# A change to a kernel

A Trainium2 kernel in raw Bass. Each change is traced through the code before it is run; then its result is given, and at the end why.

## The inputs

From the reference program:

~~~python
kernel_name = 'mk_perceiver_d2_seqx_r4_3cf217'
~~~

The reference program's inputs, by name, type and shape:

~~~text
x: float32 [128, 32, 256]
ctx_1024: float32 [128, 257, 256]
mask_BxSxS2_ik1: int32 [128, 32, 257]
L0_xattn_Wq: float32 [256, 256]
L0_xattn_bq: float32 [256]
L0_xattn_Wk: float32 [256, 256]
L0_xattn_bk: float32 [256]
L0_xattn_Wv: float32 [256, 256]
L0_xattn_bv: float32 [256]
L0_xattn_Wo: float32 [256, 256]
L0_xattn_bo: float32 [256]
L0_attn_W_in: float32 [512, 256]
L0_attn_conv_w: float32 [256, 3]
L0_attn_W_x: float32 [96, 256]
L0_attn_W_dt: float32 [256, 64]
L0_attn_b_dt: float32 [256]
L0_attn_A_log: float32 [256, 16]
L0_attn_D_param: float32 [256]
L0_attn_W_C: float32 [256, 16]
L0_attn_W_out: float32 [256, 256]
L0_ffn_w1: float32 [1024, 256]
L0_ffn_b1: float32 [1024]
L0_ffn_w2: float32 [256, 1024]
L0_ffn_b2: float32 [256]
L1_xattn_Wq: float32 [256, 256]
L1_xattn_Wk: float32 [256, 256]
L1_xattn_Wv: float32 [256, 256]
L1_xattn_Wo: float32 [256, 256]
L1_attn_w_qkv: float32 [256, 768]
L1_attn_w_proj: float32 [256, 256]
L1_attn_b_proj: float32 [256]
L1_ffn_switch_w: float32 [256, 8]
L1_ffn_switch_b: float32 [8]
L1_ffn_w1: float32 [8, 256, 1024]
L1_ffn_b1: float32 [8, 1024]
L1_ffn_w2: float32 [8, 1024, 256]
L1_ffn_b2: float32 [8, 256]
~~~

## The kernel

This version passes the check below. Parts that the changes do not touch are left out, as marked.

~~~python
from contextlib import ExitStack
import numpy as np
import concourse.bass as bass
from concourse import mybir
F32 = mybir.dt.float32
F16 = mybir.dt.float16
F8 = mybir.dt.float8e4
BF16 = mybir.dt.bfloat16
I32 = mybir.dt.int32
U32 = mybir.dt.uint32
ALU = mybir.AluOpType
ACT = mybir.ActivationFunctionType
AX = mybir.AxisListType
P = 128
D = 256
NB, T, S2 = 128, 32, 257
TOK = NB * T
NT = TOK // P
H, DH = 16, 16
# ... lines 20 to 22 left out
WS = 64.0
PS = 4096.0
BIG = 1.0e30
def wait(eng, sem, value):
    if isinstance(value, int) and value <= 0:
        return
    eng.wait_ge(sem, value)
# ... lines 30 to 70 left out
def begin_layer(nc, name, xres, norm, spent, pairs, first=None):
    with ExitStack() as ctx:
        sp = Space(nc, ctx, name, spent)
        stage = [sp.sb(f"stage{n}", list(h.shape), F32) for n, (_, h, _, _) in enumerate(pairs)]
# ... lines 75 to 77 left out
        if first:
            x_in, con_in = [sp.sem(f"x_in{n}") for n in range(4)], sp.sem("con_in")
            statistics = TileStatistics(sp, xres, norm)
# ... lines 81 to 118 left out
class TileStatistics:
# ... lines 120 to 124 left out
    def aggregate(self, dve, g):
        dve.wait_ge(self.counted, g + 1)
        dve.bn_aggr(self.norm["mv"][:, g, :], self.norm["stats"][:, g * 6:(g + 1) * 6]).then_inc(self.aggregated, 1)
    def follow(self, dve, x_done, g):
        if g >= 1:
            dve.wait_ge(x_done, g)
            self.count(dve, g - 1)
        if g >= 2:
            self.aggregate(dve, g - 2)
    def close(self, dve, x_done):
        self.follow(dve, x_done, NT)
        self.aggregate(dve, NT - 1)
# ... lines 137 to 162 left out
def masked_attention(nc, d, xres, con, norm, spent, first):
    RG, LAST = 2, S2 - 1
    SC = 0.25 / (WS * WS)
    NK, NV, NP, NW = 4, 4, 3, 3
    with ExitStack() as ctx:
# ... lines 168 to 170 left out
        W = {k: (sb(f"w{k}h", [P, C, D], F16), sb(f"w{k}l", [P, C, D], F16)) for k in "qkvo"}
        begin_layer(nc, "x0w", xres, norm, spent, [(d[pre + "W" + k], *W[k], WS) for k in "qkvo"], first)
        def parts(name, shape, turns):
            return [(sb(f"{name}h{n}", shape, F16), sb(f"{name}l{n}", shape, F16)) for n in range(turns)]
# ... lines 175 to 194 left out
        pT = [sb(f"pT{n}", [P, 2, 512], F32) for n in range(NW)]
# ... lines 196 to 202 left out
        psS, psT = ps("psS", [P, 1024]), ps("psT", [P, 1024])
# ... lines 204 to 216 left out
        taken, pv_mm, o_part, o_ext = sem("taken"), sem("pv_mm"), sem("o_part"), sem("o_ext")
# ... lines 218 to 220 left out
        wo_mm, bo_added, x_done = sem("wo_mm"), sem("bo_added"), sem("x_done")
        statistics = TileStatistics(sp, xres, norm)
        block = ctx.enter_context(nc.Block())
        SLOTS = range(NB + 2 * GB)
# ... lines 225 to 230 left out
        def flat(t):
            return t[:].rearrange("p a b -> p (a b)")
# ... lines 233 to 325 left out
        def _(pe):
# ... lines 327 to 331 left out
            def part(pair, f):
                return (f(pair[0]), f(pair[1]))
# ... lines 334 to 345 left out
            def xnT(g):
                pe.wait_ge(norm_tile.done, g + 1)
                wait(pe, x_done, g - 2)
# ... lines 349 to 379 left out
            def output(g):
                pe.wait_ge(ob_lo, g + 1)
                wait(pe, last_done, min(g + 3, NT))
                products(psA, [part(obp, lambda o: o[:, c, :]) for c in range(C)],
                         [part(W["o"], lambda w: w[:, c, :]) for c in range(C)]).then_inc(wo_mm, 1)
# ... lines 385 to 403 left out
            def scores(b):
# ... lines 405 to 409 left out
                for c in range(C):
                    for q, k in ((0, 0), (0, 1), (1, 0)):
                        for r in range(RG):
                            rows = slice(64 * r, 64 * r + 64)
                            to = r * 512 + c * LAST
# ... lines 415 to 418 left out
            def turn(b):
# ... lines 420 to 427 left out
            def attend(b):
# ... lines 429 to 433 left out
                for kt in range(2):
                    for c in range(C):
                        to = (c * 2 + b % 2) * P
# ... lines 437 to 442 left out
                last.then_inc(pv_mm, 1)
# ... lines 444 to 467 left out
        def _(act):
            def hi_xn(g):
                act.wait_ge(xnT_mm, g + 1)
                wait(act, q_mm, g)
                act.activation(flat(xnp[0]), psA, ACT.Copy).then_inc(xn_hi, 1)
# ... lines 473 to 485 left out
            def take_v(b):
                act.wait_ge(v_mm, b + 1)
                wait(act, pv_mm, b - NV + 1)
                act.activation(flat(V[b % NV]), psV[:], ACT.Copy).then_inc(v_out, 1)
            def exps(b):
                if b % GB == 0:
                    wait(act, sums_done, b // GB - 1)
                for s in range(4):
                    act.wait_ge(s_min, 4 * b + s + 1)
                    last = act.activation(prob[b % NP][:, s, :], prob[b % NP][:, s, :], ACT.Exp, bias=nm[b % NP][:, s:s + 1],
                                          scale=-1.0, accum_out=sm[b // GB % 2][:, b % GB, s:s + 1])
                last.then_inc(exp_done, 1)
            def take_pT(b):
                act.wait_ge(t_mm, b + 1)
                wait(act, pv_mm, b - NW + 1)
                act.activation(pT[b % NW][:, 0, :], psT[:, 0:512], ACT.Copy).then_inc(pt_first, 1)
            def extract(m):
                act.wait_ge(pv_mm, 2 * m + 2)
                wait(act, ob_hi, m // 2 - 1)
                act.activation(pair_of(m), own_cols(0), ACT.Copy, scale=con["mask4"][:, 0:1]).then_inc(o_part, 1)
            def hi_ob(g):
                act.wait_ge(o_norm, g + 1)
                wait(act, ob_lo, g)
                wait(act, wo_mm, g)
                for t, done in ((ob, ob_ready), (obp[0], ob_hi)):
                    for h in range(C):
                        last = act.activation(t[:, h, :], oT[g % 2][:, h].rearrange("p j t -> p (j t)"), ACT.Identity,
                                              scale=1.0, bias=bv[:, h:h + 1])
                    last.then_inc(done, 1)
            act.wait_ge(const_in, 112)
            act.activation(lastp[0][:], last32[:], ACT.Copy).then_inc(last_hi, 1)
# ... lines 517 to 548 left out
        def _(dve):
            def lo_xn(g):
                dve.wait_ge(xn_hi, g + 1)
                dve.tensor_tensor(flat(xnp[1]), psA, flat(xnp[0]), ALU.subtract).then_inc(xn_lo, 1)
# ... lines 553 to 576 left out
            def take_pT(b):
                dve.wait_ge(t_mm, b + 1)
                wait(dve, pv_mm, b - NW + 1)
                dve.tensor_copy(pT[b % NW][:, 1, :], psT[:, 512:1024]).then_inc(pt_second, 1)
            def lo_k(b):
                dve.wait_ge(k_hi, b + 1)
                wait(dve, s_mm, b - NK + 1)
                for h in range(C):
                    last = dve.scalar_tensor_tensor(K[b % NK][1][:, h, :], psK[:, h * LAST:(h + 1) * LAST], bk[:, h:h + 1],
                                                    K[b % NK][0][:, h, :], ALU.add, ALU.subtract)
                last.then_inc(k_lo, 1)
            def extract(m):
                for h in range(1, 4):
                    dve.wait_ge(o_part, 3 * m + h)
                    last = dve.scalar_tensor_tensor(pair_of(m), own_cols(h), con["mask4"][:, h:h + 1], pair_of(m),
                                                    ALU.mult, ALU.add)
                    last.then_inc(o_part if h < 3 else o_ext, 1)
# ... lines 594 to 612 left out
            def lo_ob(g):
                dve.wait_ge(ob_ready, g + 1)
                dve.wait_ge(ob_hi, g + 1)
                dve.tensor_tensor(obp[1][:], ob[:], obp[0][:], ALU.subtract).then_inc(ob_lo, 1)
            def residual(g):
                dve.wait_ge(wo_mm, g + 1)
                dve.wait_ge(bo_added, g + 1)
                row = xres[:, g * D:(g + 1) * D]
                dve.scalar_tensor_tensor(row, psA, 1.0 / (WS * WS), row, ALU.mult, ALU.add).then_inc(x_done, 1)
            dve.wait_ge(const_in, 112)
            for t in (bq, bk, bv):
                dve.tensor_scalar(t[:], t[:], WS, None, ALU.mult).then_inc(bias_ready, 1)
            dve.wait_ge(bias_ready, 3)
            dve.wait_ge(last_hi, 1)
            dve.tensor_tensor(lastp[1][:], last32[:], lastp[0][:], ALU.subtract).then_inc(last_lo, 1)
            ln(0)
            dve.wait_ge(kx_hi, 1)
            for h in range(C):
                for r in range(RG):
                    rows = slice(64 * r, 64 * r + 64)
                    last = dve.scalar_tensor_tensor(kxp[1][rows, h, r, :], psK[rows, h * NB:(h + 1) * NB], bk[rows, h:h + 1],
                                                    kxp[0][rows, h, r, :], ALU.add, ALU.subtract)
# ... lines 635 to 642 left out
            for b in SLOTS:
                g, j = b // GB, b % GB
                batch(minima, b)
                if b % 2 == 0 and 0 <= b - 4 < NB:
                    extract((b - 4) // 2)
                if j == 0:
                    group(shares, g - 1)
                    group(residual, g - 2)
                    group(to_add, g + 1)
                if j == 2:
                    group(normalise, g - 1)
                if j == 3:
                    group(last_values, g + 1)
                if j == 2 and 0 <= g - 2 < NT:
                    statistics.follow(dve, x_done, g - 2)
                batch(take_pT, b - 1)
                if j == 1:
                    group(lo_q, g + 1)
                    group(ln, g + 2)
                batch(lo_k, b + 2)
                if j == 0:
                    group(lo_xn, g + 1)
                if j == 3:
                    group(lo_ob, g - 1)
            statistics.close(dve, x_done)
def sigmoid_attention(nc, d, xres, con, norm, spent):
    RG, LAST = 2, S2 - 1
    SC = 0.25 / (WS * WS)
    with ExitStack() as ctx:
        sp = Space(nc, ctx, "x1", spent)
        sb, ps, sem = sp.sb, sp.ps, sp.sem
        pre = "L1_xattn_"
        W = {k: (sb(f"w{k}h", [P, C, D], F16), sb(f"w{k}l", [P, C, D], F16)) for k in "qkvo"}
        begin_layer(nc, "x1w", xres, norm, spent, [(d[pre + "W" + k], *W[k], WS) for k in "qkvo"])
        def parts(name, shape, turns):
            return [(sb(f"{name}h{n}", shape, F16), sb(f"{name}l{n}", shape, F16)) for n in range(turns)]
        ctx32 = [sb(f"ctx32_{n}", [P, GB, C, LAST], F32) for n in range(2)]
        ctxp = parts("ctx", [P, GB, C, LAST], 2)
        last32 = sb("last32", [P, C, NB], F32)
        (lastp,) = parts("last", [P, C, NB], 1)
# ... lines 683 to 686 left out
        (xnp,), (qp,) = parts("xn", [P, C, P], 1), parts("q", [P, C, P], 1)
        qx = sb("qx", [P, C, P], F32)
        qbd = parts("qbd", [P, C, GB, 4, T], 2)
        K, V = parts("k", [P, C, LAST], 4), parts("v", [P, 2, D], 4)
        pT = parts("pT", [P, RG, 2, C * P], 4)
# ... lines 692 to 694 left out
        (obp,) = parts("ob", [P, C, P], 1)
# ... lines 696 to 708 left out
        s_mm, sig_done, pt_hi, pt_lo, pv_mm = (sem(k) for k in ("s_mm", "sig_done", "pt_hi", "pt_lo", "pv_mm"))
        o_part, o_ext, ob_hi, ob_lo, wo_mm, x_done = (sem(k) for k in (
            "o_part", "o_ext", "ob_hi", "ob_lo", "wo_mm", "x_done"))
        statistics = TileStatistics(sp, xres, norm)
        block = ctx.enter_context(nc.Block())
        LASTI = NT // 2 - 1
        def run(eng, body):
            for i in range(LASTI + 1):
                body(i)
        def exists(i, c, off):
            return not isinstance(i, int) or 0 <= i * 8 + c + off < NB
        def at(i, c, off):
            return i + (c + off) // 8, (c + off) % 8
        def flat(t):
            return t[:].rearrange("p a b -> p (a b)")
# ... lines 724 to 728 left out
        def _(sync):
# ... lines 730 to 739 left out
            def body(i):
                for gp in range(2):
                    if not (isinstance(i, int) and i == 0):
                        load(i, gp)
            run(sync, body)
        @block.gpsimd
        def _(pool):
            def split(i, gp, j):
# ... lines 748 to 755 left out
                pool.tensor_tensor(lo[:, j], src, hi[:, j], ALU.subtract).then_inc(ctx_split, 1)
# ... lines 757 to 781 left out
            def body(i):
                for c in range(8):
                    j = c % 4
                    if not exists(i, c - j, 4):
                        continue
                    after = (i + c // 4, 1 - c // 4)
                    split(*after, j)
                    if j == 2:
                        spread(*after)
                    if j == 3:
                        last_term(*after)
            run(pool, body)
        @block.tensor
        def _(pe):
# ... lines 796 to 800 left out
            def part(pair, f):
                return (f(pair[0]), f(pair[1]))
# ... lines 803 to 814 left out
            def xnT(i, gp):
                g = i * 2 + gp
                pe.wait_ge(norm_tile.done, g + 1)
                wait(pe, x_done, g - 2)
# ... lines 819 to 837 left out
            def output(i, gp):
# ... lines 839 to 844 left out
                products(psA, [part(obp, lambda o: o[:, c, :]) for c in range(C)],
                         [part(W["o"], lambda w: w[:, c, :]) for c in range(C)]).then_inc(wo_mm, 1)
            def turn(i, c):
# ... lines 848 to 873 left out
            def scores(i, c):
# ... lines 875 to 879 left out
                for kt in range(2):
                    for half in range(C):
                        for k, q in ((0, 0), (0, 1), (1, 0)):
                            for r in range(RG):
                                rows = slice(64 * r, 64 * r + 64)
                                to = r * 512 + kt * 256 + half * P
# ... lines 886 to 890 left out
            def attend(i, c):
# ... lines 892 to 896 left out
                for kt in range(2):
                    for half in range(C):
                        to = (half * 2 + j % 2) * P
# ... lines 900 to 907 left out
                last.then_inc(pv_mm, 1)
# ... lines 909 to 915 left out
            def body(i):
                for c in range(8):
                    scores(i, c)
                    if exists(i, c, 2):
                        keys(*at(i, c, 2))
                    turn(i, c)
                    if exists(i, c, -2):
                        attend(*at(i, c, -2))
                    if exists(i, c, 1):
                        values(*at(i, c, 1))
# ... lines 926 to 930 left out
        def _(act):
            def hi_xn(i, gp):
# ... lines 933 to 935 left out
                act.activation(flat(xnp[0]), psA, ACT.Copy).then_inc(xn_hi, 1)
            def hi_q(i, gp):
# ... lines 938 to 940 left out
                act.activation(flat(qp[0]), psA, ACT.Copy).then_inc(q_hi, 1)
            def last_probs(i, gp):
# ... lines 943 to 945 left out
                act.activation(px[gp][:], psX, ACT.Sigmoid, scale=SC).then_inc(px_sig, 1)
            def probs(i, c):
                b = i * 8 + c
                act.wait_ge(s_mm, b + 1)
                act.activation(psS[c % 2][:], psS[c % 2][:], ACT.Sigmoid, scale=SC).then_inc(sig_done, 1)
            def hi_pT(i, c):
                b = i * 8 + c
                act.wait_ge(sig_done, b + 1)
                wait(act, pv_mm, b - 3)
                act.activation(pT[c % 4][0][:].rearrange("p r k n -> p (r k n)"), psS[c % 2][:], ACT.Copy, scale=PS)\
                    .then_inc(pt_hi, 1)
            def hi_k(i, c):
# ... lines 958 to 960 left out
                act.activation(flat(K[c % 4][0]), psK[:], ACT.Copy).then_inc(k_hi, 1)
            def hi_v(i, c):
                b = i * 8 + c
                act.wait_ge(v_mm, b + 1)
                wait(act, pv_mm, b - 3)
                act.activation(flat(V[c % 4][0]), psV[:], ACT.Copy).then_inc(v_hi, 1)
            def hi_ob(i, gp):
                g = i * 2 + gp
                act.wait_ge(o_ext, (g + 1) * 2)
                wait(act, wo_mm, g)
                act.activation(flat(obp[0]), oT[gp][:].rearrange("p c j t -> p (c j t)"), ACT.Copy, scale=1.0 / PS).then_inc(ob_hi, 1)
            act.wait_ge(const_in, 32)
            act.activation(lastp[0][:], last32[:], ACT.Copy).then_inc(last_hi, 1)
# ... lines 974 to 1000 left out
        def _(dve):
# ... lines 1002 to 1020 left out
            def lo_pT(i, c):
                b = i * 8 + c
                dve.wait_ge(pt_hi, b + 1)
                wait(dve, pv_mm, b - 3)
                dve.scalar_tensor_tensor(pT[c % 4][1][:].rearrange("p r k n -> p (r k n)"), psS[c % 2][:], PS,
                                         pT[c % 4][0][:].rearrange("p r k n -> p (r k n)"), ALU.mult, ALU.subtract)\
                    .then_inc(pt_lo, 1)
# ... lines 1028 to 1037 left out
            def extract(i, c):
# ... lines 1039 to 1050 left out
            def lo_ob(i, gp):
                g = i * 2 + gp
                dve.wait_ge(ob_hi, g + 1)
                dve.scalar_tensor_tensor(flat(obp[1]), oT[gp][:].rearrange("p c j t -> p (c j t)"), 1.0 / PS, flat(obp[0]),
                                         ALU.mult, ALU.subtract)\
                    .then_inc(ob_lo, 1)
            def residual(i, gp):
                g = i * 2 + gp
                dve.wait_ge(wo_mm, g + 1)
                row = xres[:, bass.ds(g * D, D)]
                statistics.follow(dve, x_done, g)
                dve.scalar_tensor_tensor(row, psA, 1.0 / (WS * WS), row, ALU.mult, ALU.add).then_inc(x_done, 1)
# ... lines 1063 to 1094 left out
def quantized_ffn(nc, d, xres, con, norm, spent):
    SPAN, HC = 4, 8
    NI = NT // 8
    with ExitStack() as ctx:
# ... lines 1099 to 1116 left out
        h_mm, h_done, y_mm, y_done, x_done = sem("h_mm"), sem("h_done"), sem("y_mm"), sem("y_done"), sem("x_done")
        statistics = TileStatistics(sp, xres, norm)
        block = ctx.enter_context(nc.Block())
        LASTI = NI - 1
        def run(eng, body):
            for i in range(LASTI + 1):
                body(i)
# ... lines 1124 to 1165 left out
            def body(i):
                for c in range(8):
                    if ahead(i, c):
                        xnT(i, c + SPAN)
                    for k in (2 * (c % SPAN), 2 * (c % SPAN) + 1):
                        hidden(i, c, k)
                    if behind(i, c):
                        out(i, c)
# ... lines 1174 to 1195 left out
            def body(i):
                for c in range(8):
                    if ahead(i, c):
                        hi_xn(i, c + SPAN)
                    for k in (2 * (c % SPAN), 2 * (c % SPAN) + 1):
                        relu(i, c, k)
            run(act, body)
        @block.vector
        def _(dve):
# ... lines 1205 to 1216 left out
            def residual(i, c):
                n = i * 8 + (c - SPAN)
                dve.wait_ge(y_mm, n + 1)
                wait(dve, x_done, n - 1)
                dve.tensor_tensor(y16[c % 2][:], psY[c % 2][:, 0:D], b2q[:], ALU.add).then_inc(y_done, 1)
                statistics.follow(dve, x_done, n)
                dve.wait_ge(y_done, n + 1)
                row = xres[:, bass.ds(n * D, D)]
                dve.tensor_tensor(row, row, y16[c % 2][:], ALU.add).then_inc(x_done, 1)
# ... lines 1226 to 1230 left out
            def body(i):
                for c in range(8):
                    if ahead(i, c):
                        lo_xn(i, c + SPAN)
                    if ahead(i, c + 1):
                        ln(i, c + SPAN + 1)
                    if behind(i, c):
                        residual(i, c)
# ... lines 1239 to 1242 left out
def begin_state_space(nc, d, xres, norm, spent, Wt, Wz, Wx, Wdt, Wc, Wout):
    pre = "L0_attn_"
    with ExitStack() as ctx:
# ... lines 1246 to 1259 left out
        parts = [(win[:, :, D:], Wz, 0), (wx[:], Wx, 2), (wdt[:], Wdt, 3), (wc[:], Wc, 4), (wout[:], Wout, 5)]
# ... lines 1261 to 1267 left out
        def _(act):
            def hi(n):
                src, to, load = parts[n]
# ... lines 1271 to 1296 left out
def state_space(nc, d, xres, con, norm, spent):
    NS, R, SLOTS = 16, 64, 8
    ST = 2 * P
    NST, J = TOK // ST, ST // T
    US, YS = 16.0, 1.0 / 32
    with ExitStack() as ctx:
# ... lines 1303 to 1341 left out
        o_mm, o_done, x_done = sem("o_mm"), sem("o_done"), sem("x_done")
        statistics = TileStatistics(sp, xres, norm)
# ... lines 1344 to 1348 left out
        def flat(t):
            return t[:].rearrange("p c t -> p (c t)")
# ... lines 1351 to 1357 left out
        def _(pool):
# ... lines 1359 to 1393 left out
            def residual(n):
                pool.wait_ge(o_done, n + 1)
                row = xres[:, n * 2 * D:(n + 1) * 2 * D]
                pool.tensor_tensor(row, row, o[:], ALU.add).then_inc(x_done, 1)
# ... lines 1398 to 1420 left out
            def part(pair, f):
                return (f(pair[0]), f(pair[1]))
# ... lines 1423 to 1534 left out
        def _(act):
            act.wait_ge(const_in, 64)
            act.activation(rate[:], a_log[:], ACT.Exp).then_inc(rate_exp, 1)
            def hi_xn(n):
                act.wait_ge(xnT_mm, n + 1)
                wait(act, z_mm, n)
                act.activation(flat(xnp[0]), psX[:], ACT.Copy).then_inc(xn_hi, 1)
            def silu(n):
                act.wait_ge(z_mm, n + 1)
                wait(act, o_done, n - 3)
                act.activation(zs[n % 4][:], psZ[:], ACT.Silu, scale=1.0 / WS).then_inc(zs_done, 1)
                act.wait_ge(xc_mm, 2 * n + 2)
                wait(act, y_done, n - 3)
                act.activation(xs[n % 4][:], psX[:], ACT.Silu, scale=1.0 / WS).then_inc(xs_done, 1)
            def hi_pb(n):
# ... lines 1550 to 1553 left out
                act.activation(Bt[0][:].rearrange("p t n -> p (t n)"), psP[:, ST:ST + 2 * NS], ACT.Copy).then_inc(pb_hi, 1)
            def softplus(n):
# ... lines 1556 to 1565 left out
                act.activation(sp_a[:], sp_a[:], ACT.Exp, scale=-1.0).then_inc(sp_exp, 1)
                act.wait_ge(sp_exp, n + 1)
                act.activation(sp_a[:], sp_a[:], ACT.Ln, bias=1.0).then_inc(sp_log, 1)
            def take_c(n):
                act.wait_ge(c_mm, n + 1)
                wait(act, y_prod, n - 3)
                act.activation(Cm[n % 4][:], psP[:], ACT.Copy, scale=YS / (WS * WS * US)).then_inc(c_done, 1)
            def hi_uT(n):
                act.wait_ge(uT_mm, n + 1)
                wait(act, drive_mm, SLOTS * (n - 1))
                act.activation(flat(uT[n % 2][0]), psP[:], ACT.Copy, scale=US).then_inc(uT_hi, 1)
# ... lines 1577 to 1606 left out
        def _(dve):
# ... lines 1608 to 1611 left out
            def lo_xn(n):
                dve.wait_ge(xn_hi, n + 1)
                dve.tensor_tensor(flat(xnp[1]), psX[:], flat(xnp[0]), ALU.subtract).then_inc(xn_lo, 1)
            def lo_pb(n):
                dve.wait_ge(pb_hi, n + 1)
                dve.scalar_tensor_tensor(PB[1][:], psP[0:96, 0:ST], 1.0 / WS, PB[0][:], ALU.mult, ALU.subtract)
                dve.tensor_tensor(Bt[1][:].rearrange("p t n -> p (t n)"), psP[:, ST:ST + 2 * NS],
                                  Bt[0][:].rearrange("p t n -> p (t n)"), ALU.subtract).then_inc(pb_lo, 1)
# ... lines 1620 to 1623 left out
            def step_size(n):
# ... lines 1625 to 1628 left out
                dve.scalar_tensor_tensor(flat(dt[n % 2]), psZ[:], 1e-5, sp_a[:], ALU.add, ALU.add).then_inc(dt_done, 1)
# ... lines 1630 to 1647 left out
            def gate(n):
                dve.wait_ge(o_mm, n + 1)
                wait(dve, x_done, n)
                dve.scalar_tensor_tensor(o[:], psS[:], 1.0 / (YS * WS), zs[n % 4][:], ALU.mult, ALU.mult).then_inc(o_done, 1)
            def count(n):
                dve.wait_ge(x_done, n + 1)
                for g in (2 * n, 2 * n + 1):
                    statistics.count(dve, g)
            def aggregate(n):
                for g in (2 * n, 2 * n + 1):
                    statistics.aggregate(dve, g)
            for n in STEPS:
# ... lines 1660 to 1671 left out
                real(aggregate, n - 2)
# ... lines 1673 to 1676 left out
            aggregate(NST - 1)
def self_attention(nc, d, xres, con, norm, spent):
    ST, NST = 2 * P, NT // 2
    U, V4 = 4, H // 4
    SC = 0.25 / (WS * WS)
    with ExitStack() as ctx:
# ... lines 1683 to 1686 left out
        begin_layer(nc, "a1w", xres, norm, spent, [(d["L1_attn_w_qkv"], *Wqkv, WS), (d["L1_attn_w_proj"], *Wp, WS)])
        b_proj = sb("b_proj", [P, D], F32)
        def parts(name, shape, turns):
            return [(sb(f"{name}h{n}", shape, F16), sb(f"{name}l{n}", shape, F16)) for n in range(turns)]
        xn = sb("xn", [P, 2, D], F32)
        (xnp,) = parts("xn", [P, C, ST], 1)
        qp, K = parts("q", [P, C, ST], 2), parts("k", [P, C, ST], 2)
        vp = parts("vp", [P, 2 * D], 2)
        V = parts("v", [P, GB, 2 * D], U)
# ... lines 1696 to 1702 stand in the diff
        psS, psO = ps("psS", [P, 2, 512]), ps("psO", [P, 1024])
        const_in = sem("const_in")
        norm_tile = LayerNorm(sp, xres, norm)
        xnT_mm, xn_hi, xn_lo = sem("xnT_mm"), sem("xn_hi"), sem("xn_lo")
        q_mm, q_hi, q_lo, qbd_ready = (sem(k) for k in ("q_mm", "q_hi", "q_lo", "qbd_ready"))
        k_mm, k_hi, k_lo, v_mm, v_hi, v_lo = (sem(k) for k in ("k_mm", "k_hi", "k_lo", "v_mm", "v_hi", "v_lo"))
        v_ready = sem("v_ready")
        s_mm, s_add, s_max, s_sub, exp_done = (sem(k) for k in ("s_mm", "s_add", "s_max", "s_sub", "exp_done"))
        s_sum, r_ready, p_norm, t_mm, pt_hi, pt_lo = (sem(k) for k in ("s_sum", "r_ready", "p_norm", "t_mm", "pt_hi", "pt_lo"))
        pv_mm, o_part, o_ext, ob_hi, ob_lo = (sem(k) for k in ("pv_mm", "o_part", "o_ext", "ob_hi", "ob_lo"))
        y_mm, b_added, x_done = sem("y_mm"), sem("b_added"), sem("x_done")
        statistics = TileStatistics(sp, xres, norm)
        block = ctx.enter_context(nc.Block())
        LASTI = NST // U - 1
        def run(eng, body):
            for i in range(LASTI + 1):
                body(i)
        def exists(i, c, off, per=2):
            return not isinstance(i, int) or 0 <= per * U * i + c + off < per * NST
        def flat(t):
            return t.rearrange("p a b -> p (a b)")
# ... lines 1724 to 1731 left out
        def _(pool):
# ... lines 1733 to 1741 left out
            def sub(i, c):
                g = i * 2 * U + c
                pool.wait_ge(s_max, g + 1)
                pool.tensor_tensor(prob[c % 2][:], prob[c % 2][:], mx[c % 2][:].unsqueeze(2).to_broadcast([P, V4 * GB, T]),
                                   ALU.subtract).then_inc(s_sub, 1)
            def norm(i, c):
                g = i * 2 * U + c
                pool.wait_ge(r_ready, g + 1)
                pool.tensor_tensor(prob[c % 2][:], prob[c % 2][:], rs[c % 2][:].unsqueeze(2).to_broadcast([P, V4 * GB, T]),
# ... lines 1751 to 1776 left out
            run(pool, body)
        @block.tensor
        def _(pe):
# ... lines 1780 to 1784 left out
            def part(pair, f):
                return (f(pair[0]), f(pair[1]))
# ... lines 1787 to 1816 left out
            def scores(i, c):
                g, turn, t = i * 2 * U + c, c // 2 % 2, c % 2
# ... lines 1819 to 1822 left out
                for v in range(V4):
                    rows = slice(v % 2 * 64, v % 2 * 64 + 64)
                    for j in range(GB):
                        cols = slice(t * P + j * T, t * P + (j + 1) * T)
                        last = products(psS[:, v % 2, v // 2 * P + j * T:v // 2 * P + (j + 1) * T],
                                        [part(qbd[turn], lambda q: q[rows, v // 2, t * GB + j].rearrange("p h q -> p (h q)"))],
                                        [part(K[turn], lambda k: k[rows, v // 2, cols])])
                last.then_inc(s_mm, 1)
            def transposes(i, c):
                g = i * 2 * U + c
                pe.wait_ge(p_norm, g + 1)
                wait(pe, pt_lo, g)
                for v in range(V4):
                    last = pe.transpose(psT[:, v * P:(v + 1) * P], prob[c % 2][:, v * GB:(v + 1) * GB, :]
# ... lines 1837 to 1846 stand in the diff
                    for j in range(GB):
# ... lines 1848 to 1857 stand in the diff
                         [part(Wp, lambda w: w[:, k, :]) for k in range(C)]).then_inc(y_mm, 1)
            for c in range(2):
                for f in (xnT, queries, keys, values):
                    f(0, c)
            scores(0, 0)
            def body(i):
                for c in range(2 * U):
                    after, front = steps(i, c)
# ... lines 1866 to 1881 stand in the diff
                n = i * U + c
                act.wait_ge(xnT_mm, n + 1)
                wait(act, v_mm, n)
                act.activation(flat(xnp[0][:]), psXV[:], ACT.Copy).then_inc(xn_hi, 1)
            def hi_q(i, c):
# ... lines 1887 to 1889 left out
                act.activation(flat(qp[c % 2][0][:]), psQK[:], ACT.Copy).then_inc(q_hi, 1)
            def hi_k(i, c):
# ... lines 1892 to 1894 left out
                act.activation(flat(K[c % 2][0][:]), psQK[:], ACT.Copy).then_inc(k_hi, 1)
            def hi_v(i, c):
                n = i * U + c
                act.wait_ge(v_mm, n + 1)
                wait(act, v_ready, n - 1)
                act.activation(vp[c % 2][0][:], psXV[:], ACT.Copy).then_inc(v_hi, 1)
            def exp(i, c):
                g = i * 2 * U + c
                act.wait_ge(s_sub, g + 1)
                act.activation(prob[c % 2][:], prob[c % 2][:], ACT.Exp).then_inc(exp_done, 1)
# ... lines 1905 to 1914 stand in the diff
            def set_out_v(i, c, j):
                n = i * U + c
                if j == 0:
                    act.wait_ge(v_lo, n + 1)
                    wait(act, pv_mm, (n - 3) * 2)
                for k in range(2):
                    last = act.activation(V[c][k][:, j, :], vp[c % 2][k][:], ACT.Copy, scale=con["row4"][:, j:j + 1])
# ... lines 1922 to 1928 stand in the diff
                act.activation(o[:], src[:, :, 0, :], ACT.Copy, scale=con["mask4"][:, 0:1]).then_inc(o_part, 1)
            for c in range(2):
                for f in (hi_xn, hi_q, hi_k, hi_v):
                    f(0, c)
            for j in range(GB):
                set_out_v(0, 0, j)
            exp(0, 0)
            def body(i):
                for c in range(2 * U):
# ... lines 1938 to 1957 stand in the diff
                n = i * U + c
                wait(dve, xnT_mm, n)
                for t in range(2):
                    norm_tile(dve, n * 2 + t, xn[:, t, :])
            def lo(i, c, hi_done, dst, psum, done):
                n = i * U + c
                dve.wait_ge(hi_done, n + 1)
                dve.tensor_tensor(flat(dst[1][:]), psum[:], flat(dst[0][:]), ALU.subtract).then_inc(done, 1)
# ... lines 1966 to 1971 left out
            def lo_v(i, c):
                n = i * U + c
                dve.wait_ge(v_hi, n + 1)
                dve.tensor_tensor(vp[c % 2][1][:], psXV[:], vp[c % 2][0][:], ALU.subtract).then_inc(v_lo, 1)
# ... lines 1976 to 1988 left out
                dve.wait_ge(exp_done, g + 1)
                dve.tensor_reduce(sm[c % 2][:], prob[c % 2][:], AX.X, ALU.add).then_inc(s_sum, 1)
                dve.wait_ge(s_sum, g + 1)
                dve.reciprocal(rs[c % 2][:], sm[c % 2][:]).then_inc(r_ready, 1)
# ... lines 1993 to 2002 stand in the diff
                    last = dve.scalar_tensor_tensor(o[:], src[:, :, h, :], con["mask4"][:, h:h + 1], o[:],
# ... lines 2004 to 2015 stand in the diff
                statistics.follow(dve, x_done, g)
                dve.scalar_tensor_tensor(row, psY[:, 0:D], 1.0 / (WS * WS), row, ALU.mult, ALU.add).then_inc(x_done, 1)
            for c in range(2):
                for f in (ln, lo_xn, lo_q, lo_k, lo_v):
# ... lines 2020 to 2022 left out
            sum_recip(0, 0)
            def body(i):
                for c in range(2 * U):
                    after, front = steps(i, c)
# ... lines 2027 to 2048 stand in the diff
    SLOTS = (TOK + E * (P - 1)) // P
    PIECE = C * F
    ROW = D + 4
    assert FC * D == PIECE and SLOTS == 39
    with ExitStack() as ctx:
        sp = Space(nc, ctx, "e1", spent)
        sb = sp.sb
        W = (sb("wh", [P, 2 * E * PIECE], F16), sb("wl", [P, 2 * E * PIECE], F16))
# ... lines 2057 to 2059 left out
        sort_tokens(nc, d, xres, con, norm, spent, W, b1, b2, owner, rows_dram)
        expert_tiles(nc, xres, con, spent, W, b1, b2, owner, rows_dram, out)
def sort_tokens(nc, d, xres, con, norm, spent, W, b1, b2, owner, rows_dram):
    E, SLOTS, PIECE = 8, owner.shape[1], 2048
    ID, ROW = D + 1, D + 4
    NPIECE = 2 * E
    U, ROUNDS = 8, NPIECE // 4
    with ExitStack() as ctx:
        sp = Space(nc, ctx, "e1r", spent)
        sb, ps, sem = sp.sb, sp.ps, sp.sem
        stage = [sb(f"stage{n}", [P, PIECE], F32) for n in range(2)]
# ... lines 2071 to 2091 left out
        w_hi, w_lo = sem("w_hi"), sem("w_lo")
# ... lines 2093 to 2099 left out
        LASTI = ROUNDS - 1
        def run(eng, body, first=0):
            for i in range(first, first + LASTI + 1):
                body(i)
        @block.sync
        def _(sync):
# ... lines 2106 to 2114 left out
            def body(i):
                for c in range(2):
                    wait_apart(sync, w_lo, i * 2 + (c - 1), passed)
                    sync.dma_start(stage[c][:], d["L1_ffn_w"][bass.ds(i * 2 + c, 1)].rearrange("a p n -> (a p) n"))\
                        .then_inc(w_in[c], 16)
            run(sync, body)
            run(sync, body, ROUNDS)
# ... lines 2122 to 2138 left out
            def body(i):
                for c in range(U):
                    if not (isinstance(i, int) and i * U + c + 1 >= NT):
                        transpose(i + (c + 1) // U, (c + 1) % U)
                    logits(i, c)
# ... lines 2144 to 2150 left out
        def _(act):
            def hi_w(i, c):
                act.wait_ge(w_in[c], i * 16 + 16)
                act.activation(W[0][:, bass.ds((i * 2 + c) * PIECE, PIECE)], stage[c][:], ACT.Copy, scale=WS).then_inc(w_hi, 1)
            def take(i, c):
# ... lines 2156 to 2158 left out
                act.activation(xnT[c % 2], psX[c % 2][:, 0:D], ACT.Copy).then_inc(xnT_done, 1)
            def body(i):
                for c in range(U):
                    if c % 4 == 0:
                        hi_w(i, c // 4)
                    take(i, c)
# ... lines 2165 to 2168 left out
            def copy_x(i, c):
                wait(act, placed[c], i * 16)
                act.activation(row[c][:, 0:D], xres[:, bass.ds((i * U + c) * D, D)], ACT.Copy).then_inc(x_copied, 1)
            def body(i):
                for c in range(U):
                    if c % 4 == 0:
                        hi_w(i + ROUNDS, c // 4)
                    copy_x(i, c)
            run(act, body)
        @block.vector
        def _(dve):
# ... lines 2180 to 2194 left out
            def lo_w(i, c):
                n = i * 2 + c
                dve.wait_ge(w_hi, n + 1)
                at = bass.ds(n * PIECE, PIECE)
                dve.scalar_tensor_tensor(W[1][:, at], stage[c][:], WS, W[0][:, at], ALU.mult, ALU.subtract).then_inc(w_lo, 1)
            def body(i):
                for c in range(U):
                    ln(i, c)
                    if c % 4 == 3:
                        lo_w(i, c // 4)
            run(dve, body)
# ... lines 2206 to 2216 left out
            did(dve.tensor_tensor(lg[:], lg[:], over_e(m1), ALU.subtract))
# ... lines 2218 to 2237 left out
            did(dve.tensor_tensor(off[:], till[:], cnt[:], ALU.subtract))
            did(dve.tensor_scalar(off[:], off[:], float(P), None, ALU.mult))
            did(dve.tensor_tensor(inc[:], inc[:], tot[:], ALU.subtract))
# ... lines 2241 to 2250 left out
            did(dve.tensor_copy(owner[:], own[:]))
            dve.wait_ge(pad_out, 16)
            def copy_meta(i, c):
                t = i * U + c
                wait(dve, placed[c], i * 16)
# ... lines 2256 to 2267 stand in the diff
            pool.dma_start(rows_dram.rearrange("(s p) f -> p s f", p=P),
                           pad[:].unsqueeze(1).to_broadcast([P, SLOTS, ROW])).then_inc(pad_out, 16)
            pool.wait_ge(pad_out, 16)
            def put(i, c):
                t = i * U + c
# ... lines 2273 to 2276 left out
            def body(i):
                for c in range(U):
                    put(i, c)
            run(pool, body)
            for c in range(U):
                pool.wait_ge(placed[c], 16 * NT // U)
def expert_tiles(nc, xres, con, spent, W, b1, b2, owner, rows_dram, out):
    SLOTS, PIECE, FC, U = owner.shape[1], 2048, 8, 8
    PROB, ID, MEAN, RSTD, ROW = D, D + 1, D + 2, D + 3, D + 4
    with ExitStack() as ctx:
        sp = Space(nc, ctx, "e1t", spent)
        sb, ps, sem = sp.sb, sp.ps, sp.sem
        NW = 4
# ... lines 2290 to 2309 left out
        LASTI = (SLOTS + U - 1) // U - 1
        def run(eng, body):
            for i in range(LASTI + 1):
                body(i)
        def exists(i, c, off):
            return not isinstance(i, int) or 0 <= i * U + c + off < SLOTS
# ... lines 2316 to 2320 left out
        def _(sync):
# ... lines 2322 to 2326 left out
            def take_weights(s):
                e = expert(sync, s // U, s % U)
                wait(sync, h_mm, 2 * (s - NW + 1))
                for k in range(2):
                    sync.dma_start(w1[:, s % NW, k, :], W[k][:, bass.ds(e * (2 * PIECE), PIECE)]).then_inc(w1_in[s % NW], 16)
# ... lines 2332 to 2374 left out
            def body(i):
                e = [expert(pe, *at(i, 0, -1)) if exists(i, 0, -1) else None]
                for c in range(U):
                    if exists(i, c, 1):
                        transpose(*at(i, c, 1))
                    if exists(i, c, 0):
                        e.append(expert(pe, i, c))
                        hidden(i, c)
                    if exists(i, c, -1):
                        outputs(*at(i, c, -1), e[c])
            run(pe, body)
        @block.scalar
        def _(act):
            def hi_xn(i, c):
# ... lines 2389 to 2391 left out
                act.activation(xnp[c % 2][0][:].rearrange("p c t -> p (c t)"), psX[:, 0:D], ACT.Copy).then_inc(xn_hi, 1)
            def take_bias(i, c):
# ... lines 2394 to 2396 left out
                act.activation(bias[c % 2][:], b1[:, bass.ds(e * FC, FC)], ACT.Copy).then_inc(bias_taken, 1)
# ... lines 2398 to 2408 left out
            def body(i):
                for c in range(U):
                    if exists(i, c, 0):
                        for k in range(4):
                            gelu(i, c, k)
                        if exists(i, c, 1):
                            hi_xn(*at(i, c, 1))
                        for k in range(4, FC):
                            gelu(i, c, k)
                        if exists(i, c, 1):
                            take_bias(*at(i, c, 1))
# ... lines 2420 to 2436 left out
            def body(i):
                for c in range(U):
                    if exists(i, c, 0):
                        hi_hid(i, c, 0)
                        hi_hid(i, c, 1)
                    if exists(i, c, -1):
                        scatter(*at(i, c, -1))
# ... lines 2444 to 2447 left out
        def _(dve):
            def normalise(i, c):
# ... lines 2450 to 2452 left out
                dve.tensor_scalar(xn[c % 2][:], row[c][:, 0:D], row[c][:, MEAN:MEAN + 1], row[c][:, RSTD:RSTD + 1],
                                  ALU.subtract, ALU.mult).then_inc(xn_done, 1)
            def lo_xn(i, c):
                s = i * U + c
                dve.wait_ge(xn_hi, s + 1)
                dve.tensor_tensor(xnp[c % 2][1][:].rearrange("p c t -> p (c t)"), psX[:, 0:D],
                                  xnp[c % 2][0][:].rearrange("p c t -> p (c t)"), ALU.subtract).then_inc(xn_lo, 1)
# ... lines 2460 to 2480 left out
            def body(i):
                for c in range(U):
                    if exists(i, c, 2):
                        normalise(*at(i, c, 2))
                    if exists(i, c, 1):
                        lo_xn(*at(i, c, 1))
                    if exists(i, c, 0):
                        lo_hid(i, c, 0)
                        lo_hid(i, c, 1)
                    if exists(i, c, -1):
                        finish(*at(i, c, -1))
# ... lines 2492 to 2533 left out
def layouts(inputs):
# ... lines 2535 to 2554 left out
    E = w1.shape[0]
# ... lines 2556 to 2571 left out
~~~

## The check

Each version is built for the chip and then run in the instruction-level simulator with its race detector on. The run must end, and the outputs must be finite and agree with the reference within bounds. A version can fail by a data race, a semaphore race, a deadlock, NaN or inf, wrong values, a read of memory that it has not written, or a refusal by the build. The simulator fills memory that was never written with NaN and refuses most reads of bytes that still belong to an earlier tile.

## Change 1, to the kernel above

~~~diff
--- before.py
+++ after.py
@@ -1696,7 +1696,7 @@
         qbd = parts("qbd", [P, C, 2 * GB, 4, T], 2)
         prob = [sb(f"prob{n}", [P, V4 * GB, T], F32) for n in range(2)]
         mx, sm, rs = ([sb(f"{k}{n}", [P, V4 * GB], F32) for n in range(2)] for k in ("mx", "sm", "rs"))
-        (pT,) = parts("pT", [P, V4, 4 * T], 1)
+        pT = parts("pT", [P, V4, 4 * T], 2)
         o = sb("o", [P, C * GB, T], F32)
         (obp,) = parts("ob", [P, C, P], 1)
         psXV, psQK, psT, psY = (ps(k, [P, 512]) for k in ("psXV", "psQK", "psT", "psY"))
@@ -1837,10 +1837,11 @@
                                         .rearrange("p j k -> p (j k)"), con["ident"][:])
                 last.then_inc(t_mm, 1)
             def attend(i, c):
-                g, turn, t = i * 2 * U + c, c // 2, c % 2
+                g = i * 2 * U + c - 1
+                turn, t = g // 2 % U, g % 2
                 pe.wait_ge(pt_lo, g + 1)
                 if t == 0:
-                    pe.wait_ge(v_ready, i * U + (c // 2 + 1))
+                    pe.wait_ge(v_ready, g // 2 + 1)
                 wait(pe, o_ext, g)
                 for v in range(V4):
                     half = slice(v % 2 * 64, v % 2 * 64 + 64)
@@ -1848,10 +1849,10 @@
                         at = v // 2 * 512 + j * P
                         last = products(psO[half, at:at + P],
                                         [part(V[turn], lambda x: x[:, j, t * D + v * 64:t * D + (v + 1) * 64])],
-                                        [part(pT, lambda p: p[:, v % 2 * 2 + v // 2, :])])
+                                        [part(pT[g % 2], lambda p: p[:, v % 2 * 2 + v // 2, :])])
                 last.then_inc(pv_mm, 1)
             def project(i, c):
-                g = i * 2 * U + (c - 1)
+                g = i * 2 * U + (c - 2)
                 pe.wait_ge(ob_lo, g + 1)
                 wait(pe, x_done, g)
                 products(psY[:, 0:D], [part(obp, lambda x: x[:, k, :]) for k in range(C)],
@@ -1866,16 +1867,19 @@
                     fe = exists(i, c // 2, 2, 1)
                     if exists(i, c, 1):
                         scores(*after)
-                    transposes(i, c)
                     if exists(i, c, -1):
-                        project(i, c)
+                        attend(i, c)
                     if fe:
                         (xnT, keys)[c % 2](*front)
-                    attend(i, c)
+                    transposes(i, c)
+                    if exists(i, c, -2):
+                        project(i, c)
                     if fe:
                         (queries, values)[c % 2](*front)
             run(pe, body)
+            attend(LASTI, 2 * U)
             project(LASTI, 2 * U)
+            project(LASTI, 2 * U + 1)
         @block.scalar
         def _(act):
             def hi_xn(i, c):
@@ -1905,10 +1909,10 @@
             def hi_pT(i, c):
                 g = i * 2 * U + c
                 act.wait_ge(t_mm, g + 1)
-                wait(act, pv_mm, g)
-                act.activation(flat(pT[0][:]), psT[:], ACT.Copy, scale=PS).then_inc(pt_hi, 1)
+                wait(act, pv_mm, g - 1)
+                act.activation(flat(pT[g % 2][0][:]), psT[:], ACT.Copy, scale=PS).then_inc(pt_hi, 1)
             def hi_ob(i, c):
-                g = i * 2 * U + c
+                g = i * 2 * U + c - 1
                 act.wait_ge(o_ext, g + 1)
                 wait(act, y_mm, g)
                 act.activation(flat(obp[0][:]), flat(o[:]), ACT.Copy, scale=1.0 / PS).then_inc(ob_hi, 1)
@@ -1922,7 +1926,7 @@
                 if j == GB - 1:
                     last.then_inc(v_ready, 1)
             def extract(i, c):
-                g = i * 2 * U + c
+                g = i * 2 * U + c - 1
                 act.wait_ge(pv_mm, g + 1)
                 wait(act, ob_lo, g)
                 src = psO[:].rearrange("p (n h t) -> p n h t", h=4, t=T)
@@ -1938,20 +1942,24 @@
                     after, front = steps(i, c)
                     fe = exists(i, c // 2, 2, 1)
                     next_v = (i + (c // 2 + 1) // U, (c // 2 + 1) % U)
-                    hi_pT(i, c)
+                    if exists(i, c, -1):
+                        extract(i, c)
                     if exists(i, c // 2, 1, 1):
                         set_out_v(*next_v, c % 2 * 2)
                     if fe:
                         (hi_xn, hi_k)[c % 2](*front)
                     if exists(i, c, 1):
                         exp(*after)
-                    extract(i, c)
+                    if exists(i, c, -1):
+                        hi_ob(i, c)
+                    hi_pT(i, c)
                     if exists(i, c // 2, 1, 1):
                         set_out_v(*next_v, c % 2 * 2 + 1)
-                    hi_ob(i, c)
                     if fe:
                         (hi_q, hi_v)[c % 2](*front)
             run(act, body)
+            extract(LASTI, 2 * U)
+            hi_ob(LASTI, 2 * U)
         @block.vector
         def _(dve):
             def ln(i, c):
@@ -1993,10 +2001,10 @@
             def lo_pT(i, c):
                 g = i * 2 * U + c
                 dve.wait_ge(pt_hi, g + 1)
-                dve.scalar_tensor_tensor(flat(pT[1][:]), psT[:], PS, flat(pT[0][:]), ALU.mult, ALU.subtract)\
+                dve.scalar_tensor_tensor(flat(pT[g % 2][1][:]), psT[:], PS, flat(pT[g % 2][0][:]), ALU.mult, ALU.subtract)\
                     .then_inc(pt_lo, 1)
             def extract(i, c):
-                g = i * 2 * U + c
+                g = i * 2 * U + c - 1
                 src = psO[:].rearrange("p (n h t) -> p n h t", h=4, t=T)
                 for h in range(1, 4):
                     dve.wait_ge(o_part, g * 3 + h)
@@ -2004,12 +2012,12 @@
                                                     ALU.mult, ALU.add)
                     last.then_inc(o_part if h < 3 else o_ext, 1)
             def lo_ob(i, c):
-                g = i * 2 * U + c
+                g = i * 2 * U + c - 1
                 dve.wait_ge(ob_hi, g + 1)
                 dve.scalar_tensor_tensor(flat(obp[1][:]), flat(o[:]), 1.0 / PS, flat(obp[0][:]), ALU.mult, ALU.subtract)\
                     .then_inc(ob_lo, 1)
             def residual(i, c):
-                g = i * 2 * U + (c - 1)
+                g = i * 2 * U + (c - 2)
                 dve.wait_ge(y_mm, g + 1)
                 dve.wait_ge(b_added, g + 1)
                 row = xres[:, bass.ds(g * D, D)]
@@ -2027,22 +2035,27 @@
                     fe = exists(i, c // 2, 2, 1)
                     if exists(i, c, 1):
                         add_max(*after)
-                    lo_pT(i, c)
                     if exists(i, c, -1):
-                        residual(i, c)
+                        extract(i, c)
                     if fe:
                         (lo_xn, lo_k)[c % 2](*front)
                     if exists(i, c, 1):
                         sum_recip(*after)
+                    if exists(i, c, -1):
+                        lo_ob(i, c)
+                    lo_pT(i, c)
+                    if exists(i, c, -2):
+                        residual(i, c)
                     if c % 2 == 0 and exists(i, c // 2, 3, 1):
                         ln(i + (c // 2 + 3) // U, (c // 2 + 3) % U)
-                    extract(i, c)
-                    lo_ob(i, c)
                     if fe:
                         (lo_q, lo_v)[c % 2](*front)
             run(dve, body)
+            extract(LASTI, 2 * U)
+            lo_ob(LASTI, 2 * U)
             residual(LASTI, 2 * U)
             statistics.close(dve, x_done)
+            residual(LASTI, 2 * U + 1)
 def experts(nc, d, xres, con, norm, spent, out):
     E, F = 8, 1024
     FC = F // P
@@ -2256,12 +2269,22 @@
                 dve.tensor_copy(row[c][:, D:ROW], meta[:].rearrange("p t k -> p (t k)")[:, bass.ds(t * 4, 4)])\
                     .then_inc(meta_copied, 1)
                 dve.tensor_copy(idx[c][:], place[:, bass.ds(t, 1)]).then_inc(meta_copied, 1)
-            def body(i):
+            def lo_quarter(i, c, q):
+                n = i * 2 + c
+                dve.wait_ge(w_hi, n + 1)
+                part = slice(q * PIECE // 4, (q + 1) * PIECE // 4)
+                to = slice(n * PIECE + q * PIECE // 4, n * PIECE + (q + 1) * PIECE // 4)
+                last = dve.scalar_tensor_tensor(W[1][:, to], stage[c][:, part], WS, W[0][:, to], ALU.mult, ALU.subtract)
+                if q == 3:
+                    last.then_inc(w_lo, 1)
+            for i in range(ROUNDS):
                 for c in range(U):
                     copy_meta(i, c)
-                    if c % 4 == 3:
-                        lo_w(i + ROUNDS, c // 4)
-            run(dve, body)
+                    if i > 0 or c >= 4:
+                        m = (i * U + c - 4) // 4
+                        lo_quarter(m // 2 + ROUNDS, m % 2, c % 4)
+            for q in range(4):
+                lo_quarter(2 * ROUNDS - 1, 1, q)
         @block.gpsimd
         def _(pool):
             pool.wait_ge(pad_ready, 2)
~~~

### Trace

1. The diff, in order.
- `pT` goes from one pair to two pairs of `[P, V4, 4*T]` F16.
- PE `attend` now works on g-1 of its slot. It takes `turn`, `t` and the `v_ready` target from g, and reads `pT[g % 2]`.
- PE `project` moves from `c - 1` to `c - 2`. The PE body is reordered, and its tail becomes attend, project, project.
- ACT `hi_pT` writes `pT[g % 2][0]` behind `pv_mm` g-1. `hi_ob` and `extract` use `c - 1`. The body is reordered and two tail calls are added.
- DVE `lo_pT` uses `pT[g % 2]`, and `extract`, `lo_ob` and `residual` are shifted in the same way. The body is reordered, and the tail becomes extract, lo_ob, residual, close, residual.
- In `sort_tokens`, the second-half `lo_w` is split into quarters, touching `stage`, `W` and `w_lo`.

2. `pT` buffers. Growth is two tiles of 4*128*2 = 1024 bytes, or 2 KiB per partition. The full total cannot be formed from the printed lines.
Can `hi_pT(g)` overwrite data still being read? It waits for `pv_mm` >= g-1, so attends 0..g-2 are complete. For g=2 that is `pv_mm` >= 1, so attend 0, the reader of pair 0, is done. `lo_pT(g)` waits for `pt_hi` g+1, which comes after that wait. For g=31 the target is 30, which covers attend 29 on pair 1. This closes.

3. `attend` indices. Slot (0,1) gives g=0, turn 0, t 0, `v_ready` 1. Slot (1,0) with U=4 gives g=7, turn 3, t 1. The tail call (3, 8) gives g=31, turn 15%4=3, t 1.
`set_out_v` for n waits for `pv_mm` (n-3)*2 before reusing `V[n % 4]`. The old contents belong to n-4, whose last attend is 2n-7 and raises `pv_mm` to 2n-6. The two agree. The t=1 attend does not wait for `v_ready`, but it follows the t=0 attend on the same PE queue. This holds.

4. `psO` and `o`. `attend(g)` waits for `o_ext` g, meaning DVE has finished extracting g-1. The ACT read of `psO` precedes that through `o_part` and DVE's `wait_ge(o_part, g * 3 + h)`. ACT `extract(g)` waits for `pv_mm` g+1 and `ob_lo` g, so `lo_ob(g-1)` has finished reading `o`. `hi_ob(g-1)` finished before that as well, because `lo_ob` waits for `ob_hi`. No unordered pair is found.

5. `obp` and `psY`. `hi_ob(g)` waits for `y_mm` g, so project g-1 has read `obp`. `lo_ob(g)` follows via `ob_hi`. `project(g)` waits for `ob_lo` g+1 and `x_done` g, so residual g-1 has read `psY`. These are sound.

6. Does the new body order form a cycle in a middle slot, s=10?
- PE: scores 11, attend 9, front, transposes 10, project 8.
- ACT: extract 9, set_out_v, front, exp 11, hi_ob 9, hi_pT 10.
- DVE: add_max 11, extract 9, front, sum_recip 11, lo_ob 9, lo_pT 10, residual 8.

Attend 9 needs `pt_lo` 10, from lo_pT 9 in slot 9, and `o_ext` 9, from extract 8 in slot 9. Transposes 10 needs `pt_lo` 10, likewise from slot 9. Project 8 needs `ob_lo` 9, from lo_ob 8 in slot 9, and `x_done` 8, from residual 7 in slot 9. hi_ob 9 needs `y_mm` 9 from project 8, which has all its inputs. hi_pT 10 needs `t_mm` 11 and `pv_mm` 9, and attend 8 supplies the latter. Residual 8 needs `y_mm` 9 and `b_added` 9. The pool's body lines are left out and unchanged. No cycle shows among the printed waits.

7. First slot. In slot 0 attend, extract, hi_ob and lo_ob are skipped by `exists(i, c, -1)`, and project and residual by `exists(i, c, -2)`. Slot 1 runs attend 0, and slot 2 runs project 0 with g=0. All three engines guard matching calls, so the counts line up.

8. End of the layer, with NT=32, LASTI=3 and U=4. Slot 31 performs attend 30, project 29, extract 30, hi_ob 30, lo_ob 30, lo_pT 31 and residual 29. `x_done` is then 30.
- PE tail: attend 31, project(3,8) with g=24+6=30, project(3,9) with g=31.
- ACT tail: extract 31, then hi_ob 31 behind `y_mm` 31, which project 30 supplies.
- DVE tail: extract 31, lo_ob 31, residual(3,8) with g=30, which raises `x_done` to 31.

9. What comes next on DVE? The line is `statistics.close(dve, x_done)`. Its body is `self.follow(dve, x_done, NT)`, and `follow` with g=32 issues `dve.wait_ge(x_done, g)`, that is `x_done` >= 32. Can anything else supply the thirty-second increment? The printed increment of this layer's `x_done` is in DVE `residual`: `row, ALU.mult, ALU.add).then_inc(x_done, 1)`, once per tile. The one for tile 31 is `residual(LASTI, 2 * U + 1)`, placed after `close` in the same DVE instruction stream. In the old tail, `residual(LASTI, 2 * U)` with `c - 1` was tile 31 and stood before `close`.

10. Could the wait be passed over so that the later residual runs first? The overview page of the Trainium skill gives each engine its own instruction stream and program counter, and the Vector queue is strict FIFO. DVE therefore stays at `x_done` >= 32 with the value at 31. PE project 31 needs `x_done` 31 and `ob_lo` 32, both present, so it completes. Its result does not raise `x_done`. The layer cannot finish on any schedule. Pool increments of `x_done` would need to stand in the unprinted pool lines. The passing counts already give 32 from DVE alone, with `follow(g)` expecting exactly g before residual g, so an additional source is not supported by the code.

11. `sort_tokens` quarters. With ROUNDS=4, slot (0,4) gives m=0, q=0. Slot (3,7) gives m=27//4=6, q=3. The last four calls take i=7, c=1, n=15. Each n receives quarters 0..3 and a single `w_lo` increment on the last, as before. `stage` reuse for m needs `w_lo` of m-2, whose quarters end at slot 4m-1, while ACT takes m at slot 4m. The DVE work ahead of that in this loop waits only on earlier placements and on `w_hi` of earlier pieces. Nothing wrong shows here, though execution would not arrive at this point.

12. Weighing. Buffers, `V` turns, PSUM hand-offs and the steady-state order all hold in the printed lines. The tail of `self_attention` has DVE waiting for an increment that only its own later instruction makes, and this is certain on every schedule. The forecast is a hang at the end of that layer.

Verdict before the run: it deadlocks (chance of passing: 2 in 100).

### Result

The version deadlocked.

~~~text
DeadlockException: Deadlock detected!
simulate(): machine quiescent with 8 timeline(s) still parked — deadlock:
  Core 0: DVE waits for an instruction of its own.
  Core 0: DVE is stuck at I-48544 (BNStats, kernel.py:124): a1_x_done (Sem173) is 31 and must be >= 32. DVE I-48555 (TensorScalarPtr, kernel.py:2025) would add 1, but comes 6 instructions after this wait, on the same engine.
  Core 0: PL is stuck at I-48570 (EventSemaphore, just before kernel.py:2291): barrier_Pool_Activation_PE_DVE_SP_gather (Sem96) is 3 and must be >= 4. DVE I-48565 (Drain, just before kernel.py:2194) would add 1, but comes 8 instructions after I-48544, where DVE is stuck; 12 more instructions would add to it.
  Core 0: PE is stuck at I-48564 (EventSemaphore, just before kernel.py:2143): barrier_Pool_Activation_PE_DVE_SP_release (Sem97) is 0 and must be >= 1. PL I-48571 (EventSemaphore, just before kernel.py:2291) would add 4, but comes 1 instruction after I-48570, where PL is stuck; 3 more instructions would add to it.
  Core 0: SP is stuck at I-48568 (EventSemaphore, just before kernel.py:55): barrier_Pool_Activation_PE_DVE_SP_release (Sem97) is 0 and must be >= 1. PL I-48571 (EventSemaphore, just before kernel.py:2291) would add 4, but comes 1 instruction after I-48570, where PL is stuck; 3 more instructions would add to it.
  ... the rest is left out
~~~

## Trying a fix

Step 9 found this fault. Its wait is the message's BNStats I-48544, with a1_x_done at 31 against 32; TensorScalarPtr I-48555, six instructions later on DVE, is the misplaced residual. The printed barrier entries follow from it; the rest is cut. The last residual must precede close.

~~~diff
--- before.py
+++ after.py
@@ -2055,6 +2055,6 @@
             lo_ob(LASTI, 2 * U)
             residual(LASTI, 2 * U)
+            residual(LASTI, 2 * U + 1)
             statistics.close(dve, x_done)
-            residual(LASTI, 2 * U + 1)
 def experts(nc, d, xres, con, norm, spent, out):
     E, F = 8, 1024
~~~

Residual 31 now needs x_done 31 for its own follow, which residual 30 supplies, and y_mm 32 from project 31, whose inputs ob_lo 32 and x_done 31 are present. It raises x_done to 32, and close then counts tile 31 and aggregates tiles 30 and 31. No space or count changes. The remaining risk is the first execution of the quartered split in sort_tokens, whose ranges and w_lo counts agree in the printed lines. Chance of passing: 93 in 100.

The patched version passed the check.

The run confirms that the exchange of the two tail calls ends the hang, and that the build, values and race checks pass in simulation; the patched version was not run on a chip. It cures the fault: tile 31 is added before it is counted. It gives up no part of the change. Residual 31 also waits for `b_added` 32, whose increments stand in left-out lines; the pass shows that they arrive. The quartered `lo_w` passed with the rest, not in a test of its own. No printed line shows another place to mend.

## Why change 1 failed

The deciding rule is that an engine cannot pass its own unmet wait to reach the increment. The message says so, and the Trainium skill's PSUM page calls the VectorE queue strict FIFO. Before the change the tail held a single `residual`, for the last tile, so `close` stood after every increment that DVE owed. By the same rule a chip would hang too, though that was not run.

The trace in hindsight. The forecast was right. Steps 8 and 9 decided it, and step 10 shows that nothing else frees DVE. Step 6 rests on a Pool body and on increments of `b_added` that are not printed, and step 10 inferred that Pool adds nothing to `x_done`. The message bears out both for that run: PL stands at the end barrier, past its layer work. That PE also stands at a barrier agrees with step 10, where project 31 completes. Step 11, on the quarters of `lo_w`, was not reached by the failing run. The patched version keeps those lines and passed.

To carry over. When a software pipeline is deepened by one slot, list the drained tail calls on each engine with their tile numbers, and check that any closing wait for the full count stands after the last increment that its own engine must make.
